# A change to a kernel

A Trainium2 kernel in raw Bass. Each change is traced through the code before it is run; then its result is given, and at the end why.

## The reference

~~~python
import numpy as np
import jax
import jax.numpy as jnp
def _softmax(x, axis=-1):
    return jax.nn.softmax(x, axis=axis)
def _gelu(x):
    return jax.nn.gelu(x, approximate=True)
def _silu(x):
    return jax.nn.silu(x)
def _sigmoid(x):
    return jax.nn.sigmoid(x)
def _layernorm(x, axis=-1, eps=1e-5):
    m = jnp.mean(x, axis=axis, keepdims=True)
    v = jnp.var(x, axis=axis, keepdims=True)
    return (x - m) / jnp.sqrt(v + eps)
def _scatter_add(tgt, idx, src, axis=0):
    return tgt.at[idx].add(src)
def _segment_sum(src, seg, n):
    return jax.ops.segment_sum(src, seg, n)
kernel_name = 'mk_adj_preln_d1_adj_128_438da9'
def setup_inputs(seed: int = 0):
    np.random.seed(seed)
    _w = jnp.asarray
    def _rec_inputs():
        import jax
        import jax.numpy as jnp
        _gk = jax.random.key(seed)
        x = 0.0002279 + 0.9999 * jax.random.normal(jax.random.fold_in(_gk, 1), (8192, 128), jnp.float32)
        _a = jax.random.bernoulli(jax.random.fold_in(_gk, 2), 0.000488281, (8192, 8192))
        adj = _a.astype(jnp.int32)
        return x, adj
    x, adj = _rec_inputs()
    def _L0_gnn_setup():
        import jax, jax.numpy as jnp
        import numpy as np
        N, D = (8192, 128)
        key = jax.random.key(seed)
        k1, k2, k3 = jax.random.split(key, 3)
        adj = jax.random.randint(k1, (N, N), 0, 2, dtype=jnp.int32)
        emb = jax.random.normal(k2, (N, D), dtype=jnp.float32)
        attn = jax.random.normal(k3, (2 * D, 1), dtype=jnp.float32)
        return {'adj': adj, 'emb': emb, 'attn': attn}
    _L0_gnn_all = _L0_gnn_setup()
    _L0_gnn_in = {k: v for k, v in _L0_gnn_all.items() if k in ('attn', )}
    del _L0_gnn_all
    return {
        "x": x,
        "adj": adj,
        "L0_gnn_attn": _L0_gnn_in["attn"],
    }
def reference(x, adj, L0_gnn_attn):
    import jax
    import jax.numpy as jnp
    def _L0_gnn_ref(adj, emb, attn):
        import jax, jax.numpy as jnp
        import numpy as np
        N, D = (8192, 128)
        d = emb.shape[1]
        s_i = emb @ attn[:d]
        s_j = emb @ attn[d:]
        e = jax.nn.leaky_relu(s_i + s_j.T, negative_slope=0.2)
        neg_inf = jnp.float32(-1000000000.0)
        e = e + jnp.where(adj > 0, jnp.float32(0.0), neg_inf)
        alpha = jax.nn.softmax(e, axis=1)
        return alpha @ emb
    h = jnp.maximum(_layernorm(x, axis=-1), 0.0)
    x = x + _L0_gnn_ref(adj, h, L0_gnn_attn)
    return x
_drawn_inputs = setup_inputs
def setup_inputs(seed=0):
    import zlib
    import numpy as np
    out = dict(_drawn_inputs(seed))
    spreads = {}
    factors = {}
    for name, (base, spread) in spreads.items():
        noise = np.random.default_rng([zlib.crc32(name.encode()), seed]).standard_normal(out[name].shape)
        drawn = base * np.exp(spread * noise) if base else spread * noise
        out[name] = jnp.asarray(drawn.astype(out[name].dtype))
    for name, factor in factors.items():
        out[name] = (out[name] * factor).astype(out[name].dtype)
    return out
~~~

## The kernel

This version passes the check below. Parts that the changes do not touch are left out, as marked.

~~~python
import concourse.bass as bass
from concourse import mybir
from contextlib import ExitStack
def graph_attention_kernel(nc: bass.Bass, x: bass.AP, adj: bass.AP, attn: bass.AP, out: bass.AP):
    fp32, bf16, i32 = mybir.dt.float32, mybir.dt.bfloat16, mybir.dt.int32
    ALU = mybir.AluOpType
    ACT = mybir.ActivationFunctionType
    AX = mybir.AxisListType
    ds = bass.ds
    P = 128
    N, D = x.shape
    TILES = N // P
    PAIRS = TILES // 2
    HALF = N // 2
    CHUNKS = 8
    WORDS = N // CHUNKS
    BANK = 512
    BANKS = WORDS // BANK
    QUARTERS = 4
    PART = WORDS // QUARTERS
    CAND = 8 * QUARTERS
    CODES = CAND * CHUNKS
    BIAS = (2 ** CHUNKS - 1) * WORDS // 2
    MANTISSA = 23
    INDEX = 10
    EXPONENT = 255 << MANTISSA
    FIRST = (127 + INDEX) * WORDS - 1
    EMPTY = WORDS - 0.5
    SKIP = float(2 ** 20)
    COLS = D + 4
    ONE, SJ, SI, ROW = D, D + 1, D + 2, D + 3
    REC = CAND + 2
    SLOTS = 12
    OWN = 4
    SEG = 8
    SEGS = PAIRS // SEG
    DEEP = 16
    CLOSING = 3
    BODY = PAIRS - CLOSING
    DEEP_PARTS = (3, 3, 3, 3, 4)
    DEEP_MIX = 6
    FAR = float(2 * N)
    MASKED = -1.0e9
    NOTHING = -1.0e30
    EPS = 1e-5
    CALM = 31.99
    XC = 4
    XT = TILES // XC
    RING = 3
    IDS = 4
    DC = 32
    DW = N // DC
    DB = DW // P
    LONE = 4
    EARLY = 23
    FIRST_STEP = EARLY + 1
    LAST = 1
    LONE_CAP = (64, 32)
    LONE_PARTS = (4, 2)
    LONE_TILES = (slice(0, 2 * EARLY), slice(2 * EARLY, TILES))
    LONE_BUFS = 3
    DEAD = 40
    table = nc.dram_tensor("h_table", [N + 1, COLS], fp32).ap()
# ... lines 64 to 68 left out
    with ctx:
        def sb(name, shape, dt):
            return ctx.enter_context(nc.sbuf_tensor(name, shape, dt))
        def pb(name, shape, dt):
            return ctx.enter_context(nc.psum_tensor(name, shape, dt))
        def sem(name):
            return ctx.enter_context(nc.semaphore(name))
# ... lines 76 to 92 left out
        before = sb("before", [P, P], bf16)
        ones = sb("ones", [P, P], bf16)
        prior = sb("prior", [P, 2, 2], bf16)
# ... lines 96 to 145 left out
        score_m = sb("score_m", [P, DEEP], fp32)
# ... lines 147 to 168 left out
        def end(size, dt):
            at = taken[0]
            taken[0] += size
            return adj_ring[:, 1, at:at + size].bitcast(dt)
# ... lines 173 to 180 left out
        def early(size, dt):
            at = early_taken[0]
            early_taken[0] += size
            return early_x[:, at:at + size].bitcast(dt)
# ... lines 185 to 280 left out
        near_m_in = sem("near_m_in")
        scoring_m = sem("scoring_m")
# ... lines 283 to 325 left out
        FIND = 14
        FLAG = 6
        SCORE = 6
        MIX = 18
        FIND_M = 13
        SCORE_M = 4
        MIX_M = 18
        SIZING = 11
        LONE_MARK = 6
        LONE_HOT = 8
        LONE_IDS = 6
        FAR_STEPS = 11
        MIXES = {p: [p - 2] for p in range(2, PAIRS)}
# ... lines 339 to 346 left out
            def load_pair(p):
                for s in range(4):
                    if p > 0:
                        sp.wait_ge(signed, 4 * p + s - 3)
                    sp.dma_start(adj_ring[:, s, :], adj_t[2 * p + s // 2, :, (s % 2) * HALF:(s % 2 + 1) * HALF]) \
                        .then_inc(adj_in[s], 16)
            def store_pair(g):
                sp.wait_ge(pair_mixed, g + 1)
                sp.dma_start(out_t[:, 2 * g:2 * g + 2, :], mixed[:, g % 2, :, :]).then_inc(stored[g % 2], 16)
# ... lines 356 to 378 left out
        def _(pool):
# ... lines 380 to 385 left out
            pool.wait_ge(consts, 1)
            nc.gpsimd.memset(place_w[32:64, :], 1.0 / 32)
            nc.gpsimd.iota(place[0:32, :], pattern=[[1, WORDS // 32], [0, 32]], base=0, channel_multiplier=0,
                           allow_small_or_imprecise_dtypes=True)
            nc.gpsimd.iota(place[32:64, :], pattern=[[0, WORDS // 32], [1, 32]], base=0, channel_multiplier=0,
                           allow_small_or_imprecise_dtypes=True).then_inc(consts, 1)
            pool.wait_ge(consts, 2)
            for c in range(CHUNKS):
                nc.gpsimd.affine_select(out=pack_w[:, c, :], in_=pack_w[:, c, :], compare_op=ALU.not_equal,
                                        fill=float(2 ** c * WORDS // 2), base=0, pattern=[[-1, P]],
                                        channel_multiplier=1)
            nc.gpsimd.affine_select(out=ident[:, :], in_=ident[:, :], compare_op=ALU.not_equal, fill=1.0,
                                    base=0, pattern=[[-1, P]], channel_multiplier=1)
            nc.gpsimd.affine_select(out=before[:, :], in_=ones[:, :], compare_op=ALU.is_gt, fill=0.0,
                                    base=0, pattern=[[1, P]], channel_multiplier=-1).then_inc(consts, 1)
            nc.gpsimd.memset(near[:, :, :, :], 0.0).then_inc(near_zeroed, 1)
            for c in range(CHUNKS):
                nc.gpsimd.memset(code_mask[:, c:c + 1], 2 ** c * WORDS + WORDS - 1)
            nc.gpsimd.memset(fill[:, :], SKIP)
            nc.gpsimd.memset(floor[:, :, :], EMPTY)
            nc.gpsimd.memset(fresh[:, :], 0.0)
            nc.gpsimd.iota(entry[:, :], pattern=[[1, P]], base=-int(FAR), channel_multiplier=0,
                           allow_small_or_imprecise_dtypes=True)
            nc.gpsimd.iota(tile_no[:, :], pattern=[[1, TILES]], base=1, channel_multiplier=0,
                           allow_small_or_imprecise_dtypes=True)
            nc.gpsimd.iota(row_far[:, :], pattern=[[1, TILES]], base=int(FAR), channel_multiplier=TILES,
                           allow_small_or_imprecise_dtypes=True)
            nc.gpsimd.iota(h_all[:, :, ROW], pattern=[[1, TILES]], base=1, channel_multiplier=TILES,
                           allow_small_or_imprecise_dtypes=True)
            nc.gpsimd.memset(near_m[:, :, :], 0.0)
            nc.gpsimd.memset(x_m[:, :], 0.0).then_inc(near_zeroed, 1)
            pool.wait_ge(near_zeroed, 2)
            nc.gpsimd.memset(fill[:, 0:1], float(WORDS // 2))
            nc.gpsimd.memset(fill[:, 2 * OWN:2 * OWN + 1], float(WORDS // 2))
            nc.gpsimd.memset(floor[:, 0, 0:1], -1.0)
            nc.gpsimd.memset(floor[:, 2, 0:1], -1.0)
            nc.gpsimd.memset(fresh[:, 0:1], NOTHING).then_inc(consts, 1)
            last = slice((XC - 1) * XT, TILES)
            pool.wait_ge(scaled, 2 * XC)
            for t in range((XC - 1) * XT, TILES):
                nc.gpsimd.tensor_scalar(h_all[:, t, 0:D], x_all[:, t, :], rstd[:, t:t + 1], shift[:, t:t + 1],
                                        ALU.mult, ALU.add).then_inc(pool_scaled, 1)
            pool.wait_ge(pool_scaled, XT)
            nc.gpsimd.tensor_scalar(h_all[:, last, 0:D], h_all[:, last, 0:D], 0.0, None, ALU.max).then_inc(h_last, 1)
            for c in range(XC):
                pool.wait_ge(scores_ready, 2 * c + 2)
                pool.dma_start(table_t[:, c * XT:(c + 1) * XT, :], h_all[:, c * XT:(c + 1) * XT, :]) \
                    .then_inc(table_out, 16)
            pool.wait_ge(h_mean_ready, 2)
            pool.dma_start(table[0:1, :], mean_row).then_inc(table_out, 16)
            pool.wait_ge(table_out, 16 * (XC + 1))
            last_code = pool.to_reg(N)
            last_row = pool.to_reg(N - 1)
            pool.sem_inc(far_free, 1)
            def gather_pair(p):
                pool.wait_ge(near_id_ready, p + 1)
                if p >= RING:
                    pool.wait_ge(pair_mixed, p - RING + 1)
                for k in range(SLOTS):
                    pool.indirect_dma_start(
                        out=near[:, p % RING, k, :], out_offset=None, in_=table,
                        in_offset=bass.IndirectOffsetOnAxis(ap=near_id[:, p % IDS, k:k + 1], axis=0),
                        bounds_check=last_code, oob_is_err=False).then_inc(near_in[p % RING], 16)
            def gather_m(m, slots):
                if slots[0] == 0:
                    pool.wait_ge(id_m_ready, m + 1)
                    if m > 0:
                        pool.wait_ge(mixed_m_ready, m)
                    pool.indirect_dma_start(
                        out=x_m[:, :], out_offset=None, in_=x,
                        in_offset=bass.IndirectOffsetOnAxis(ap=row_m[:, m % 2:m % 2 + 1], axis=0),
                        bounds_check=last_row, oob_is_err=False).then_inc(x_m_in, 16)
                for k in slots:
                    pool.indirect_dma_start(
                        out=near_m[:, k, :], out_offset=None, in_=table,
                        in_offset=bass.IndirectOffsetOnAxis(ap=id_m[:, k:k + 1], axis=0),
                        bounds_check=last_code, oob_is_err=False).then_inc(near_m_in, 16)
            def store_m(m):
                pool.wait_ge(mixed_m_ready, m + 1)
                for e in range(2):
                    pool.wait_ge(stored[e], 16 * (m + 1) * SEG // 2)
                pool.indirect_dma_start(
                    out=out, out_offset=bass.IndirectOffsetOnAxis(ap=row_m[:, m % 2:m % 2 + 1], axis=0),
                    in_=mixed_m[:, 0, :], in_offset=None,
                    bounds_check=last_row, oob_is_err=False).then_inc(stored_m, 16)
            def load_lone(b):
                pool.wait_ge(lone_id_ready[b], 1)
                pool.indirect_dma_start(
                    out=lone_x[b], out_offset=None, in_=x,
                    in_offset=bass.IndirectOffsetOnAxis(ap=lone_id[b][:, 0:1], axis=0),
                    bounds_check=last_row, oob_is_err=False).then_inc(lone_x_in[b], 16)
            def store_lone(b):
                pool.wait_ge(lone_out_ready[b], 1)
                for e in range(2):
                    pool.wait_ge(stored[e], 16 * (((EARLY, PAIRS)[b] + 1 - e) // 2))
                pool.indirect_dma_start(
                    out=out, out_offset=bass.IndirectOffsetOnAxis(ap=lone_id[b][:, 0:1], axis=0),
                    in_=lone_out[b], in_offset=None,
                    bounds_check=last_row, oob_is_err=False).then_inc(lone_stored[b], 16)
            for p in range(PAIRS):
                gather_pair(p)
                if p == FIRST_STEP + 2:
                    load_lone(0)
                m = p // SEG - 1
                if m >= 0 and p % SEG < len(DEEP_PARTS):
                    at = sum(DEEP_PARTS[:p % SEG])
                    gather_m(m, range(at, at + DEEP_PARTS[p % SEG]))
                if m >= 0 and p % SEG == DEEP_MIX:
                    store_m(m)
                if p == FIRST_STEP + 3 + LONE_PARTS[0] - 1:
                    store_lone(0)
            load_lone(LAST)
            gather_m(SEGS - 1, range(0, DEEP))
            pool.wait_ge(sizes_ready, 2)
            tiles = pool.value_load(far_tiles[0:1, 0:1], min_val=1, max_val=TILES)
            parts = pool.value_load(far_parts[0:1, 0:1], min_val=1, max_val=DC)
            for e in range(2):
                pool.wait_ge(stored[e], 16 * PAIRS // 2)
            with pool.Fori(0, tiles) as t:
                with pool.Fori(0, parts) as c:
                    pool.wait_ge(far_out_ready, DC * t + c + 1)
                    pool.sem_inc(pool_passed, 1)
                    pool.indirect_dma_start(
                        out=out, out_offset=bass.IndirectOffsetOnAxis(ap=far_id[:, 0:1], axis=0),
                        in_=far_out, in_offset=None,
                        bounds_check=last_row, oob_is_err=False).then_inc(far_stored, 16)
                    pool.wait_ge(far_stored, 16 * DC * t + 16 * c + 16)
                    pool.sem_inc(far_free, 1)
            store_m(SEGS - 1)
            store_lone(LAST)
            pool.wait_ge(stored_m, 16 * SEGS)
            pool.wait_ge(lone_stored[0], 16)
            pool.wait_ge(lone_stored[LAST], 16)
        @block.scalar
        def _(act):
            act.wait_ge(consts, 1)
            def sign_tile(t, halves=(0, 1)):
                for h in halves:
                    n = 2 * t + h
                    act.wait_ge(adj_in[n % 4], 16 * (n // 4) + 16)
                    if n >= 4:
                        act.wait_ge(packed, n - 3)
                    nc.scalar.activation(sign_ring[:, n % 4, :], adj_ring[:, n % 4, :], ACT.Sign, bias=half_neg[:, :],
                                         accum_out=degree[:, t, h:h + 1]).then_inc(signed, 1)
            def root_quarter(c):
                cs = slice(c * XT, (c + 1) * XT)
                act.wait_ge(setup, 8 * c + 8)
                nc.scalar.activation(rstd[:, cs], var[:, cs], ACT.Sqrt).then_inc(std_ready, 1)
            def relu_quarter(c):
                act.wait_ge(scaled, 2 * c + 2)
                for t in range(c * XT, (c + 1) * XT):
                    nc.scalar.activation(h_all[:, t, 0:D], x_all[:, t, :], ACT.Relu,
                                         bias=shift[:, t:t + 1], scale=rstd[:, t:t + 1]).then_inc(h_ready, 1)
            def exp_pair(g):
                act.wait_ge(below_ready, g + 1)
                nc.scalar.activation(weight[:, g % 2, :], below[:, g % 2, :], ACT.Exp).then_inc(weight_ready, 1)
            def exp_m(m):
                act.wait_ge(below_m_ready, m + 1)
                nc.scalar.activation(weight_m[:, :], below_m[:, :], ACT.Exp, accum_out=total_m[:, :]) \
                    .then_inc(weight_m_ready, 1)
            def write_diagonals(g):
                i = g - BODY
                act.wait_ge(weight_d_ready, i + 1)
                if i >= 2:
                    act.wait_ge(closing_ready, i - 1)
                for k in range(4 * OWN):
                    nc.scalar.activation(diagonal[:, i % 2, k, :], ident[:, :], ACT.Copy,
                                         scale=weight_d[:, i, k:k + 1]).then_inc(diagonal_ready, 1)
            def close_pair(g):
                act.wait_ge(closing_ready, g - BODY + 1)
                act.wait_ge(stored[g % 2], 16 * (g // 2))
                nc.scalar.activation(mixed[:, g % 2, :, :].rearrange("p a d -> p (a d)"), closing[g - BODY], ACT.Copy) \
                    .then_inc(pair_mixed, 1)
            def store_pair(g):
                act.wait_ge(pair_mixed, g + 1)
                act.dma_start(out_t[:, 2 * g:2 * g + 2, :], mixed[:, g % 2, :, :]).then_inc(stored[g % 2], 16)
            root_quarter(0)
            root_quarter(1)
            relu_quarter(0)
            root_quarter(2)
            root_quarter(3)
            relu_quarter(1)
            sign_tile(0)
            relu_quarter(2)
            sign_tile(1)
            def exp_lone(b, c):
                part = lone_p[b][c % len(lone_p[b])]
                act.wait_ge(lone_masked[b], c + 1)
                nc.scalar.activation(part, part, ACT.Exp).then_inc(lone_exp[b], 1)
            def exp_step(p):
                for g in MIXES.get(p, []):
                    exp_pair(g)
                m = p // SEG - 1
                if m >= 0 and p % SEG == DEEP_MIX - 1:
                    exp_m(m)
                if FIRST_STEP <= p - 1 < FIRST_STEP + LONE_PARTS[0]:
                    exp_lone(0, p - 1 - FIRST_STEP)
            for p in range(1, PAIRS):
                sign_tile(2 * p, (0,))
                exp_step(p - 1)
                sign_tile(2 * p, (1,))
                sign_tile(2 * p + 1)
            exp_step(PAIRS - 1)
            act.wait_ge(signed, 4 * PAIRS)
            write_diagonals(BODY)
            exp_pair(BODY + 1)
            close_pair(BODY)
            write_diagonals(BODY + 1)
            close_pair(BODY + 1)
            store_pair(BODY + 1)
            for c in range(LONE_PARTS[LAST]):
                exp_lone(LAST, c)
            exp_pair(BODY + 2)
            write_diagonals(BODY + 2)
            close_pair(BODY + 2)
            store_pair(BODY + 2)
            act.wait_ge(sizes_ready, 2)
            tiles = act.value_load(far_tiles[0:1, 0:1], min_val=1, max_val=TILES)
            parts = act.value_load(far_parts[0:1, 0:1], min_val=1, max_val=DC)
            with act.Fori(0, tiles) as t:
                with act.Fori(0, parts) as c:
                    act.wait_ge(far_neg_ready, DC * t + c + 1)
                    act.sem_inc(act_passed, 1)
                    nc.scalar.activation(far_p, far_masked, ACT.Exp, bias=far_neg[:, :]).then_inc(far_exp, 1)
                    nc.scalar.activation(far_scale[:, :], far_old[:, :], ACT.Exp, bias=far_neg[:, :]) \
                        .then_inc(far_exp, 1)
                    act.wait_ge(far_turned, DC * t + c + 1)
                    act.sem_inc(act_passed, 1)
                    nc.scalar.activation(far_pt, far_u, ACT.Copy).then_inc(far_pt_ready, 1)
            exp_m(SEGS - 1)
        @block.vector
        def _(dve):
            nc.vector.memset(h_all[:, :, ONE:ONE + 1], 1.0).then_inc(ones_ready, 1)
            def stats_quarter(c):
                cs = slice(c * XT, (c + 1) * XT)
                m = 8 * c
                dve.wait_ge(x_in[c], 16)
                for t in range(c * XT, (c + 1) * XT):
                    nc.vector.bn_stats(out=stats[:, t, :], in_=x_all[:, t, :]).then_inc(stat_done, 1)
                dve.wait_ge(stat_done, (c + 1) * XT)
                nc.vector.tensor_tensor(mean[:, cs], stats[:, cs, 1], stats[:, cs, 4], ALU.add).then_inc(setup, 1)
                nc.vector.tensor_tensor(gap[:, cs], stats[:, cs, 1], stats[:, cs, 4], ALU.subtract).then_inc(setup, 1)
                nc.vector.tensor_tensor(var[:, cs], stats[:, cs, 2], stats[:, cs, 5], ALU.add).then_inc(setup, 1)
                dve.wait_ge(setup, m + 3)
                nc.vector.tensor_tensor(gap[:, cs], gap[:, cs], gap[:, cs], ALU.mult).then_inc(setup, 1)
                nc.vector.tensor_scalar(mean[:, cs], mean[:, cs], 0.5, None, ALU.mult).then_inc(setup, 1)
                nc.vector.tensor_scalar(var[:, cs], var[:, cs], 1.0 / D, EPS, ALU.mult, ALU.add).then_inc(setup, 1)
                dve.wait_ge(setup, m + 6)
                nc.vector.tensor_scalar(gap[:, cs], gap[:, cs], 0.25, None, ALU.mult).then_inc(setup, 1)
                dve.wait_ge(setup, m + 7)
                nc.vector.tensor_tensor(var[:, cs], var[:, cs], gap[:, cs], ALU.add).then_inc(setup, 1)
            def scale_quarter(c):
                cs = slice(c * XT, (c + 1) * XT)
                dve.wait_ge(std_ready, c + 1)
                nc.vector.reciprocal(rstd[:, cs], rstd[:, cs]).then_inc(scaled, 1)
                dve.wait_ge(scaled, 2 * c + 1)
                nc.vector.scalar_tensor_tensor(shift[:, cs], mean[:, cs], -1.0, rstd[:, cs], ALU.mult, ALU.mult) \
                    .then_inc(scaled, 1)
            def score_quarter(c, a):
                if c == 0 and a == 0:
                    dve.wait_ge(attn_in, 16)
                    dve.wait_ge(near_zeroed, 1)
                if c < XC - 1:
                    dve.wait_ge(h_ready, (c + 1) * XT)
                else:
                    dve.wait_ge(h_last, 1)
                if c > 0:
                    dve.wait_ge(scores_ready, 2 * c + a - 1)
                prods = products[:, a * XT * D:(a + 1) * XT * D].rearrange("p (t d) -> p t d", d=D)
                nc.vector.tensor_tensor(
                    prods, h_all[:, c * XT:(c + 1) * XT, 0:D],
                    attn_b[:, a * D:(a + 1) * D].unsqueeze(1).broadcast_to([P, XT, D]), ALU.mult) \
                    .then_inc(products_ready, 1)
                dve.wait_ge(products_ready, 2 * c + a + 1)
                nc.vector.tensor_reduce(h_all[:, c * XT:(c + 1) * XT, (SI, SJ)[a]], prods, AX.X, ALU.add) \
                    .then_inc(scores_ready, 1)
            def max_tile(t):
                p = t // 2
                dve.wait_ge(packed, 2 * t + 2)
                if t % 2 == 0 and p >= 2:
                    dve.wait_ge(listed, p - 1)
                for q in range(QUARTERS):
                    last = nc.vector.max(out=cand[:, p % 2, t % 2, 8 * q:8 * q + 8],
                                         in_=words[t % 3][:, q * PART:(q + 1) * PART])
                last.then_inc(maxed, 1)
            best_f = best[:, :, :].rearrange("p g k -> p (g k)")
            floor_f = floor[:, :, :].rearrange("p g k -> p (g k)")
            def find_pair(p):
                f = FIND * p
                e = p % 2
                dve.wait_ge(maxed, 2 * p + 2)
                nc.vector.tensor_copy(cand_i[:, :, :], cand[:, e, :, 0:CAND]).then_inc(find, 1)
                least = cand[:, e, :, 0:CAND].rearrange("p a (q k) -> p a q k", k=8)[:, :, :, 7]
                nc.vector.tensor_reduce(fullest[:, :], least, AX.X, ALU.max).then_inc(find, 1)
                nc.vector.tensor_copy(cand[:, e, :, CAND:REC], h_all[:, 2 * p:2 * p + 2, SI:ROW + 1]).then_inc(find, 1)
                dve.wait_ge(find, f + 1)
                nc.vector.tensor_tensor(
                    codes[:, :, :, :].rearrange("p a w c -> p (a w) c"),
                    cand_i[:, :, :].rearrange("p a w -> p (a w)").unsqueeze(2).broadcast_to([P, 2 * CAND, CHUNKS]),
                    code_mask[:, :].unsqueeze(1).broadcast_to([P, 2 * CAND, CHUNKS]), ALU.bitwise_and) \
                    .then_inc(find, 1)
                dve.wait_ge(find, f + 4)
                nc.vector.max(out=best_f[:, 0:8], in_=codes[:, 0, :, :].rearrange("p w c -> p (w c)"))
                nc.vector.max(out=best_f[:, 8:16], in_=codes[:, 1, :, :].rearrange("p w c -> p (w c)")) \
                    .then_inc(find, 1)
                dve.wait_ge(find, f + 5)
                nc.vector.tensor_scalar(floor[:, 3::-2, ::-1], best[:, 1::2, :], EMPTY, None, ALU.max).then_inc(find, 1)
                dve.wait_ge(find, f + 6)
                nc.vector.tensor_tensor(invalid[:, p % IDS, :], best_f[:, :], floor_f[:, :], ALU.is_lt) \
                    .then_inc(find, 1)
                dve.wait_ge(find, f + 7)
                nc.vector.tensor_tensor(best[:, 1, :], best[:, 1, :], best[:, 3, ::-1], ALU.max).then_inc(find, 1)
                dve.wait_ge(find, f + 8)
                nc.vector.scalar_tensor_tensor(unused[:, :], best_f[:, 0:SLOTS], EMPTY, fill[:, :],
                                               ALU.is_lt, ALU.mult).then_inc(find, 1)
                nc.vector.tensor_scalar(chunk[:, :], best_f[:, 0:SLOTS].bitcast(i32), MANTISSA, INDEX,
                                        ALU.arith_shift_right, ALU.logical_shift_left).then_inc(find, 1)
                dve.wait_ge(find, f + 10)
                nc.vector.tensor_scalar(power[:, :], best_f[:, 0:SLOTS].bitcast(i32), EXPONENT, None,
                                        ALU.bitwise_and).then_inc(find, 1)
                nc.vector.tensor_tensor(unused[:, :], unused[:, :], best_f[:, 0:SLOTS], ALU.add).then_inc(find, 1)
                dve.wait_ge(find, f + 11)
                nc.vector.scalar_tensor_tensor(offset[:, :], chunk[:, :], -float(FIRST), power[:, :].bitcast(fp32),
                                               ALU.add, ALU.subtract).then_inc(find, 1)
                dve.wait_ge(find, f + 13)
                nc.vector.tensor_tensor(near_id[:, p % IDS, :], offset[:, :], unused[:, :], ALU.add) \
                    .then_inc(near_id_ready, 1)
                nc.vector.tensor_reduce(missing[:, :], invalid[:, p % IDS, :].rearrange("p (a k) -> p a k", a=2),
                                        AX.X, ALU.add).then_inc(find, 1)
            def flag_pair(p):
# ... lines 716 to 735 left out
                nc.vector.tensor_scalar(flag[:, p % 2, :], listable[:, ts], 0.0, None, ALU.is_lt) \
                    .then_inc(flagging, 1)
                if p % SEG == 0:
                    nc.vector.memset(prior[:, p % 2, 0:1], 0.0).then_inc(flagging, 1)
                else:
# ... lines 741 to 745 left out
            def key_pair(p):
                ts = slice(2 * p, 2 * p + 2)
                dve.wait_ge(ranked, p + 1)
                nc.vector.scalar_tensor_tensor(key[:, ts], flag[:, p % 2, :], -FAR, place_at, ALU.mult, ALU.add) \
                    .then_inc(keyed, 1)
                dve.wait_ge(keyed, p + 1)
                for a in range(2):
                    nc.vector.tensor_scalar(one_hot[:, p % 2, a, :], entry[:, :], key[:, 2 * p + a:2 * p + a + 1],
                                            None, ALU.is_equal).then_inc(hot_ready, 1)
# ... lines 755 to 785 left out
            def score_pair(g):
                s = SCORE * g
                e = g % RING
                own = 2 * OWN
                dve.wait_ge(near_in[e], 16 * SLOTS * (g // RING) + 16 * SLOTS)
                nc.vector.tensor_scalar(score[:, 0:own], near[:, e, 0:own, SJ], h_all[:, 2 * g, SI:SI + 1], None,
                                        ALU.add).then_inc(scoring, 1)
                nc.vector.tensor_scalar(score[:, own:own + OWN], near[:, e, own:SLOTS, SJ],
                                        h_all[:, 2 * g + 1, SI:SI + 1], None, ALU.add).then_inc(scoring, 1)
                nc.vector.tensor_scalar(score[:, own + OWN:2 * own], near[:, e, own - 1:OWN - 1:-1, SJ],
                                        h_all[:, 2 * g + 1, SI:SI + 1], None, ALU.add).then_inc(scoring, 1)
                dve.wait_ge(scoring, s + 3)
                nc.vector.scalar_tensor_tensor(valid_score[:, :], invalid[:, g % IDS, :], NOTHING, score[:, :],
                                               ALU.mult, ALU.add).then_inc(scoring, 1)
                dve.wait_ge(scoring, s + 4)
                nc.vector.scalar_tensor_tensor(leaky[:, :], valid_score[:, :], 0.2, valid_score[:, :],
                                               ALU.mult, ALU.max).then_inc(scoring, 1)
                dve.wait_ge(scoring, s + 5)
                leaky_k = leaky[:, :].rearrange("p (a k) -> p a k", a=2)
                nc.vector.tensor_reduce(top[:, :], leaky_k, AX.X, ALU.max).then_inc(scoring, 1)
                dve.wait_ge(scoring, s + 6)
                nc.vector.tensor_tensor(below[:, g % 2, :].rearrange("p (a k) -> p a k", a=2), leaky_k,
                                        top[:, :].unsqueeze(2).broadcast_to([P, 2, own]), ALU.subtract) \
                    .then_inc(below_ready, 1)
            def add_pair(g):
                m = MIX * g
                e = g % RING
                own = 2 * OWN
                dve.wait_ge(weight_ready, g + 1)
                weight_k = weight[:, g % 2, :].rearrange("p (a k) -> p a k", a=2)
                nc.vector.tensor_reduce(total[:, :], weight_k, AX.X, ALU.add).then_inc(mixing, 1)
                dve.wait_ge(mixing, m + 1)
                nc.vector.reciprocal(inv[:, :], total[:, :]).then_inc(mixing, 1)
                dve.wait_ge(mixing, m + 2)
                nc.vector.tensor_tensor(weight_n[:, :].rearrange("p (a k) -> p a k", a=2), weight_k,
                                        inv[:, :].unsqueeze(2).broadcast_to([P, 2, own]), ALU.mult) \
                    .then_inc(mixing, 1)
                dve.wait_ge(mixing, m + 3)
                if g >= 2:
                    dve.wait_ge(stored[g % 2], 16 * (g // 2))
                done = 3
                for k in range(own):
                    for a in range(2):
                        slot = k if a == 0 else own + k if k < OWN else SLOTS - 1 - k
                        acc = mixed[:, g % 2, a, :]
                        base = x_all[:, 2 * g + a, :] if k == 0 else acc
                        if k > 0:
                            dve.wait_ge(mixing, m + done - 1)
                        ins = nc.vector.scalar_tensor_tensor(
                            acc, near[:, e, slot, 0:D], weight_n[:, a * own + k:a * own + k + 1], base,
                            ALU.mult, ALU.add)
                        final = k == own - 1 and a == 1
                        ins.then_inc(pair_mixed if final else mixing, 1)
                        done += 1
                assert done - 1 == MIX
            def weigh_pair(g):
                m = MIX * BODY + 2 * (g - BODY)
                dve.wait_ge(weight_ready, g + 1)
                weight_k = weight[:, g % 2, :].rearrange("p (a k) -> p a k", a=2)
                nc.vector.tensor_reduce(total[:, :], weight_k, AX.X, ALU.add).then_inc(mixing, 1)
                dve.wait_ge(mixing, m + 1)
                nc.vector.reciprocal(inv[:, :], total[:, :]).then_inc(mixing, 1)
                dve.wait_ge(mixing, m + 2)
                nc.vector.tensor_tensor(weight_d[:, g - BODY, :].rearrange("p (a k) -> p a k", a=2), weight_k,
                                        inv[:, :].unsqueeze(2).broadcast_to([P, 2, 2 * OWN]), ALU.mult) \
                    .then_inc(weight_d_ready, 1)
            def find_deep(m):
                f = FIND_M * m
                dve.wait_ge(listed, SEG * m + SEG)
                if m > 1:
                    dve.wait_ge(stored_m, 16 * (m - 1))
# ... lines 857 to 888 left out
                nc.vector.tensor_tensor(id_m[:, :], offset_m[:, :], absent_m[:, :], ALU.add).then_inc(id_m_ready, 1)
            def score_deep(m):
                s = SCORE_M * m
                dve.wait_ge(near_m_in, 16 * DEEP * (m + 1))
                nc.vector.tensor_scalar(score_m[:, :], near_m[:, :, SJ], si_m[:, 0:1], None, ALU.add) \
                    .then_inc(scoring_m, 1)
                dve.wait_ge(scoring_m, s + 1)
                nc.vector.scalar_tensor_tensor(valid_m[:, :], unused_m[:, :], NOTHING, score_m[:, :],
                                               ALU.mult, ALU.add).then_inc(scoring_m, 1)
                dve.wait_ge(scoring_m, s + 2)
                nc.vector.scalar_tensor_tensor(leaky_m[:, :], valid_m[:, :], 0.2, valid_m[:, :], ALU.mult, ALU.max) \
                    .then_inc(scoring_m, 1)
                dve.wait_ge(scoring_m, s + 3)
                nc.vector.tensor_reduce(top_m[:, :], leaky_m[:, :], AX.X, ALU.max).then_inc(scoring_m, 1)
                dve.wait_ge(scoring_m, s + 4)
                nc.vector.tensor_scalar(below_m[:, :], leaky_m[:, :], top_m[:, 0:1], None, ALU.subtract) \
                    .then_inc(below_m_ready, 1)
            def add_deep(m):
                s = MIX_M * m
                dve.wait_ge(weight_m_ready, m + 1)
                nc.vector.reciprocal(inv_m[:, :], total_m[:, :]).then_inc(mixing_m, 1)
                dve.wait_ge(mixing_m, s + 1)
                nc.vector.tensor_scalar(weight_nm[:, :], weight_m[:, :], inv_m[:, 0:1], None, ALU.mult) \
                    .then_inc(mixing_m, 1)
                dve.wait_ge(mixing_m, s + 2)
                dve.wait_ge(x_m_in, 16 * m + 16)
                if m > 0:
                    dve.wait_ge(stored_m, 16 * m)
                for k in range(DEEP):
                    acc = mixed_m[:, k % 2, :]
                    if k == 1:
                        ins = nc.vector.tensor_scalar(acc, near_m[:, k, 0:D], weight_nm[:, k:k + 1], None, ALU.mult)
                    else:
                        if k > 1:
                            dve.wait_ge(mixing_m, s + 1 + k)
                        ins = nc.vector.scalar_tensor_tensor(
                            acc, near_m[:, k, 0:D], weight_nm[:, k:k + 1], x_m[:, :] if k == 0 else acc,
                            ALU.mult, ALU.add)
                    ins.then_inc(mixing_m, 1)
                dve.wait_ge(mixing_m, s + MIX_M)
                nc.vector.tensor_tensor(mixed_m[:, 0, :], mixed_m[:, 0, :], mixed_m[:, 1, :], ALU.add) \
                    .then_inc(mixed_m_ready, 1)
# ... lines 931 to 997 left out
                                               ALU.add, ALU.add).then_inc(lone_id_ready[b], 1)
                dve.wait_ge(lone[b], n + 5)
                nc.vector.tensor_scalar(lone_max[b], lone_max_leaky[b], MASKED, None, ALU.add).then_inc(lone[b], 1)
            def lone_part(b, c):
                lt = TILES // LONE_PARTS[b]
                ts = slice(c * lt, (c + 1) * lt)
                form = [P, lt, LONE_CAP[b]]
                part = lone_p[b][c % len(lone_p[b])]
                tiled = part.rearrange("p (t e) -> p t e", e=LONE_CAP[b])
                if c >= len(lone_p[b]):
                    dve.wait_ge(lone_summed[b], c - len(lone_p[b]) + 1)
                nc.vector.tensor_tensor(tiled, lone_si_b[b].unsqueeze(1).broadcast_to(form),
                                        h_all[:, ts, SJ].unsqueeze(2).broadcast_to(form), ALU.add) \
                    .then_inc(lone_masking[b], 1)
                dve.wait_ge(lone_masking[b], 2 * c + 1)
                nc.vector.scalar_tensor_tensor(part, part, 0.2, part, ALU.mult, ALU.max).then_inc(lone_masking[b], 1)
                if c == 0:
                    dve.wait_ge(lone[b], LONE_MARK + LONE_HOT + LONE_IDS)
                dve.wait_ge(lone_masking[b], 2 * c + 2)
                nc.vector.scalar_tensor_tensor(tiled, tiled, MASKED, lone_max[b].unsqueeze(1).broadcast_to(form),
                                               ALU.add, ALU.subtract).then_inc(lone_masked[b], 1)
            def lone_add(c):
                n = LONE_MARK + LONE_HOT + LONE_IDS
                acc = lone_acc[0:LONE_CAP[0], :]
                dve.wait_ge(lone_summed[0], c + 1)
                if c == 0:
                    nc.vector.tensor_copy(acc, lone_sum[0]).then_inc(lone[0], 1)
                else:
                    dve.wait_ge(lone[0], n + c)
                    nc.vector.tensor_tensor(acc, acc, lone_sum[0], ALU.add).then_inc(lone[0], 1)
            def lone_end(b):
                n = LONE_MARK + LONE_HOT + LONE_IDS + (LONE_PARTS[0], 0)[b]
                e = LONE_CAP[b]
                total = (lone_acc[0:e, :], lone_sum[b])[b]
                if b == 0:
                    dve.wait_ge(lone[0], n)
                else:
                    dve.wait_ge(lone_summed[b], LONE_PARTS[b])
                nc.vector.reciprocal(lone_inv[b][0:e, :], total[:, ONE:ONE + 1]).then_inc(lone[b], 1)
                dve.wait_ge(lone_x_in[b], 16)
                dve.wait_ge(lone[b], n + 1)
                nc.vector.scalar_tensor_tensor(lone_out[b][0:e, :], total[:, 0:D], lone_inv[b][0:e, 0:1],
                                               lone_x[b][0:e, :], ALU.mult, ALU.add).then_inc(lone_out_ready[b], 1)
            def lone_begin(p):
                if 0 <= p - FIRST_STEP - 3 < LONE_PARTS[0]:
                    lone_add(p - FIRST_STEP - 3)
                if p == FIRST_STEP + 3 + LONE_PARTS[0] - 1:
                    lone_end(0)
            def lone_step(p):
                if p == FIRST_STEP - 2:
                    lone_mark(0)
                if p == FIRST_STEP - 1:
                    lone_compact(0)
                if p == FIRST_STEP:
                    lone_bounds(0)
            def lone_close(p):
                if 0 <= p - FIRST_STEP < LONE_PARTS[0]:
                    lone_part(0, p - FIRST_STEP)
            stats_quarter(0)
            stats_quarter(1)
            scale_quarter(0)
            scale_quarter(1)
            stats_quarter(2)
            stats_quarter(3)
            scale_quarter(2)
            scale_quarter(3)
            for c in range(XC):
                for a in range(2):
                    score_quarter(c, a)
            dve.wait_ge(scores_ready, 2 * XC)
            nc.vector.tensor_reduce(extreme[:, 0:1], h_all[:, :, SJ], AX.X, ALU.max).then_inc(extreme_ready, 1)
            nc.vector.tensor_reduce(extreme[:, 1:2], h_all[:, :, SJ], AX.X, ALU.min, negate=True) \
                .then_inc(extreme_ready, 1)
            dve.wait_ge(h_summed, 1)
            nc.vector.memset(mean_row[:, D:COLS], 0.0).then_inc(h_mean_ready, 1)
            nc.vector.tensor_scalar(mean_row[:, 0:D], listing[0:1, 0:D], 1.0 / N, None, ALU.mult) \
                .then_inc(h_mean_ready, 1)
            dve.wait_ge(consts, 4)
            max_tile(0)
            dve.wait_ge(extreme_turned, 1)
            nc.vector.tensor_reduce(extreme_t[:, :], rank[0:2, 0:P], AX.X, ALU.max).then_inc(extreme_t_ready, 1)
            max_tile(1)
            find_pair(0)
            dve.wait_ge(extreme_spread, 1)
            nc.vector.tensor_scalar(most[:, :], rank[:, 128:129], -1.0, CALM, ALU.mult, ALU.add) \
                .then_inc(bounds_ready, 1)
            nc.vector.tensor_scalar(least_si[:, :], rank[:, 129:130], 1.0, -5.0 * CALM, ALU.mult, ALU.add) \
                .then_inc(bounds_ready, 1)
            nc.vector.tensor_copy(top_sj[:, :], rank[:, 128:129]).then_inc(bounds_ready, 1)
            dve.wait_ge(bounds_ready, 3)
            nc.vector.tensor_scalar(above[:, :], h_all[:, :, SI], most[:, 0:1], None, ALU.is_gt) \
                .then_inc(bounds_ready, 1)
            dve.wait_ge(bounds_ready, 4)
            nc.vector.scalar_tensor_tensor(wild[:, :], h_all[:, :, SI], least_si[:, 0:1], above[:, :],
                                           ALU.is_lt, ALU.max).then_inc(bounds_ready, 1)
            flag_pair(0)
            for p in range(1, PAIRS):
                mixes = MIXES.get(p, [])
                m = p // SEG - 1
                lone_begin(p)
                if m >= 0 and p % SEG == DEEP_MIX:
                    add_deep(m)
                max_tile(2 * p)
                for g in mixes:
                    score_pair(g)
                key_pair(p - 1)
                max_tile(2 * p + 1)
                find_pair(p)
                flag_pair(p)
                if m >= 0 and p % SEG == 0:
                    find_deep(m)
                if p == PAIRS - 1:
                    lone_mark(LAST)
                    key_pair(p)
                    weigh_pair(BODY)
                    lone_compact(LAST)
                    score_pair(BODY + 1)
                    find_deep(SEGS - 1)
                    weigh_pair(BODY + 1)
                    mark_severe()
                    lone_bounds(LAST)
                    for c in range(LONE_PARTS[LAST]):
                        lone_part(LAST, c)
                    size_loop()
                    dve.sem_inc(far_used, 1)
                    break
                lone_step(p)
                for g in mixes:
                    add_pair(g)
                if m >= 0 and p % SEG == DEEP_MIX - 1:
                    score_deep(m)
                lone_close(p)
            score_pair(BODY + 2)
            weigh_pair(BODY + 2)
            dve.wait_ge(sizes_ready, 2)
            tiles = dve.value_load(far_tiles[0:1, 0:1], min_val=1, max_val=TILES)
            parts = dve.value_load(far_parts[0:1, 0:1], min_val=1, max_val=DC)
            dve.wait_ge(sizing, SIZING)
            with dve.Fori(0, tiles) as t:
                with dve.Fori(0, parts) as c:
                    def step(k):
                        dve.wait_ge(far_step, FAR_STEPS * DC * t + FAR_STEPS * c + k)
                        dve.sem_inc(dve_passed, 1)
                    dve.wait_ge(far_free, DC * t + c + 1)
                    dve.sem_inc(dve_passed, 1)
                    dve.wait_ge(far_h_in, 16 * DC * t + 16 * c + 16)
                    dve.sem_inc(dve_passed, 1)
                    nc.vector.tensor_scalar(far_sj[:, :], far_h[:, :, SJ], 0.0, None, ALU.add) \
                        .then_inc(far_own_ready, 1)
                    nc.vector.tensor_scalar(far_si[:, :], h_all[:, ds(t, 1), SI], 0.0, None, ALU.add) \
                        .then_inc(far_step, 1)
                    nc.vector.tensor_scalar(far_id[:, :], far_rows[:, ds(t, 1)], 0.0, None, ALU.add) \
                        .then_inc(far_step, 1)
                    nc.vector.tensor_scalar(far_old[:, :], far_run[:, :], fresh[:, ds(c, 1)], None, ALU.add) \
                        .then_inc(far_step, 1)
                    dve.wait_ge(far_adj_in, 16 * DC * t + 16 * c + 16)
                    dve.sem_inc(dve_passed, 1)
                    nc.vector.tensor_scalar(far_pen, far_adj, 0.0, MASKED, ALU.is_le, ALU.mult).then_inc(far_masked_out, 1)
                    step(3)
                    dve.wait_ge(far_spread, DC * t + c + 1)
                    dve.sem_inc(dve_passed, 1)
                    nc.vector.tensor_scalar(far_raw, far_t, far_si[:, 0:1], None, ALU.add).then_inc(far_step, 1)
                    step(4)
                    nc.vector.scalar_tensor_tensor(far_leaky, far_raw, 0.2, far_raw, ALU.mult, ALU.max) \
                        .then_inc(far_step, 1)
                    step(5)
                    dve.wait_ge(far_masked_out, DC * t + c + 1)
                    dve.sem_inc(dve_passed, 1)
                    nc.vector.tensor_tensor(far_masked, far_leaky, far_pen, ALU.add).then_inc(far_step, 1)
                    step(6)
                    nc.vector.tensor_reduce(far_part[:, :], far_masked, AX.X, ALU.max).then_inc(far_step, 1)
                    step(7)
                    nc.vector.tensor_tensor(far_new[:, :], far_part[:, :], far_old[:, :], ALU.max).then_inc(far_step, 1)
                    step(8)
                    nc.vector.tensor_scalar(far_neg[:, :], far_new[:, :], -1.0, None, ALU.mult) \
                        .then_inc(far_neg_ready, 1)
                    nc.vector.tensor_scalar(far_run[:, :], far_new[:, :], 0.0, None, ALU.add).then_inc(far_step, 1)
                    dve.wait_ge(far_summed, DC * t + c + 1)
                    dve.sem_inc(far_used, 1)
                    nc.vector.scalar_tensor_tensor(far_acc, far_acc, far_scale[:, 0:1], far_sum,
                                                   ALU.mult, ALU.add).then_inc(far_step, 1)
                    step(10)
                    nc.vector.reciprocal(far_inv[:, :], far_acc[:, ONE:ONE + 1]).then_inc(far_step, 1)
                    step(11)
                    dve.wait_ge(far_x_in, 16 * DC * t + 16 * c + 16)
                    dve.sem_inc(dve_passed, 1)
                    nc.vector.scalar_tensor_tensor(far_out, far_acc[:, 0:D], far_inv[:, 0:1], far_x,
                                                   ALU.mult, ALU.add).then_inc(far_out_ready, 1)
            score_deep(SEGS - 1)
            add_deep(SEGS - 1)
            lone_end(LAST)
        @block.tensor
        def _(pe):
            pe.wait_ge(consts, 3)
            def sum_quarter(c):
                if c < XC - 1:
                    pe.wait_ge(h_ready, (c + 1) * XT)
                else:
                    pe.wait_ge(h_last, 1)
                for t in range(c * XT, (c + 1) * XT):
                    last = nc.tensor.matmul(listing[0:1, 0:D], h_all[:, t, ONE:ONE + 1], h_all[:, t, 0:D],
                                            start=(t == 0), stop=(t == TILES - 1))
                if c == XC - 1:
                    last.then_inc(h_summed, 1)
            def pack_tile(t):
                at = words[t % 3]
                if t >= 3:
                    pe.wait_ge(maxed, t - 2)
                for k in range(BANKS):
                    nc.tensor.matmul(at[:, k * BANK:(k + 1) * BANK], place_w[:, :],
                                     place[:, k * BANK:(k + 1) * BANK], start=True, stop=False)
                for c in range(CHUNKS):
                    h, o = c // (CHUNKS // 2), (c % (CHUNKS // 2)) * WORDS
                    n = 2 * t + h
                    if c % (CHUNKS // 2) == 0:
                        pe.wait_ge(signed, n + 1)
                    for k in range(BANKS):
                        last = nc.tensor.matmul(at[:, k * BANK:(k + 1) * BANK], pack_w[:, c, :],
                                                sign_ring[:, n % 4, o + k * BANK:o + (k + 1) * BANK],
                                                start=False, stop=(c == CHUNKS - 1))
                    if c % (CHUNKS // 2) == CHUNKS // 2 - 1:
                        last.then_inc(packed, 1)
            def rank_pair(p):
                e = p % 2
                pe.wait_ge(flags_ready, p + 1)
                if p > 0:
                    pe.wait_ge(keyed, p)
                if p >= FIRST_STEP - 1:
                    pe.wait_ge(lone[0], LONE_MARK + LONE_HOT)
                if p >= FIRST_STEP:
                    pe.wait_ge(lone_id_ready[0], 1)
# ... lines 1229 to 1233 left out
            def list_pair(p):
                pe.wait_ge(hot_ready, 2 * p + 2)
                if p % SEG == 0 and p > 0:
                    pe.wait_ge(find_m, FIND_M * (p // SEG))
                for a in range(2):
                    last = nc.tensor.matmul(listing[:, 0:REC], one_hot[:, p % 2, a, :], cand[:, p % 2, a, :],
                                            start=(p % SEG == 0 and a == 0), stop=(p % SEG == SEG - 1 and a == 1))
                last.then_inc(listed, 1)
            def mix_pair(g):
# ... lines 1243 to 1272 left out
            def lone_matmuls(b, c):
                e = LONE_CAP[b]
                lt = TILES // LONE_PARTS[b]
                part = lone_p[b][c % len(lone_p[b])]
                pe.wait_ge(lone_exp[b], c + 1)
                if b == 0 and c > 0:
                    pe.wait_ge(lone[b], LONE_MARK + LONE_HOT + LONE_IDS + c)
                first, final = b == 0 or c == 0, b == 0 or c == LONE_PARTS[b] - 1
                for k in range(lt):
                    last = nc.tensor.matmul(lone_sum[b], part[:, k * e:(k + 1) * e], h_all[:, c * lt + k, 0:ONE + 1],
                                            start=(first and k == 0), stop=(final and k == lt - 1))
                last.then_inc(lone_summed[b], 1)
            pe.wait_ge(ones_ready, 1)
# ... lines 1286 to 1355 left out
_INS = ['x', 'adj', 'L0_gnn_attn']
_OUTS = [((8192, 128), 'float32')]
def kernel(**inputs):
# ... lines 1359 to 1364 left out
    for name in _INS:
        a = _np.ascontiguousarray(inputs[name])
        arrays[f"in_{name}_dram"] = a
        args.append(nc.dram_tensor(f"in_{name}_dram", a.shape, _mybir.dt.from_np(a.dtype), kind="ExternalInput").ap())
    for i, (shape, dtype) in enumerate(_OUTS):
        dt = _mybir.dt.from_np(_np.dtype(dtype))
        args.append(nc.dram_tensor(f"out_{i}_dram", shape, dt, kind="ExternalOutput").ap())
# ... lines 1372 to 1375 left out
~~~

## The check

Each version is built for the chip and then run in the instruction-level simulator with its race detector on. The run must end, and the outputs must be finite and agree with the reference within bounds. A version can fail by a data race, a semaphore race, a deadlock, NaN or inf, wrong values, a read of memory that it has not written, or a refusal by the build. The simulator fills memory that was never written with NaN and refuses most reads of bytes that still belong to an earlier tile.

## Change 1, to the kernel above

~~~diff
--- before.py
+++ after.py
@@ -483,6 +483,8 @@
                     in_=lone_out[b], in_offset=None,
                     bounds_check=last_row, oob_is_err=False).then_inc(lone_stored[b], 16)
             for p in range(PAIRS):
+                if p >= SEG and p % SEG == DEEP_MIX + 1:
+                    store_m(p // SEG - 1)
                 gather_pair(p)
                 if p == FIRST_STEP + 2:
                     load_lone(0)
@@ -490,8 +492,6 @@
                 if m >= 0 and p % SEG < len(DEEP_PARTS):
                     at = sum(DEEP_PARTS[:p % SEG])
                     gather_m(m, range(at, at + DEEP_PARTS[p % SEG]))
-                if m >= 0 and p % SEG == DEEP_MIX:
-                    store_m(m)
                 if p == FIRST_STEP + 3 + LONE_PARTS[0] - 1:
                     store_lone(0)
             load_lone(LAST)
@@ -576,7 +576,7 @@
                 for g in MIXES.get(p, []):
                     exp_pair(g)
                 m = p // SEG - 1
-                if m >= 0 and p % SEG == DEEP_MIX - 1:
+                if m >= 0 and p % SEG == DEEP_MIX:
                     exp_m(m)
                 if FIRST_STEP <= p - 1 < FIRST_STEP + LONE_PARTS[0]:
                     exp_lone(0, p - 1 - FIRST_STEP)
@@ -1095,11 +1095,13 @@
                 mixes = MIXES.get(p, [])
                 m = p // SEG - 1
                 lone_begin(p)
-                if m >= 0 and p % SEG == DEEP_MIX:
+                if m >= 0 and p % SEG == DEEP_MIX + 1:
                     add_deep(m)
                 max_tile(2 * p)
                 for g in mixes:
                     score_pair(g)
+                if m >= 0 and p % SEG == DEEP_MIX:
+                    score_deep(m)
                 key_pair(p - 1)
                 max_tile(2 * p + 1)
                 find_pair(p)
~~~

### Trace

1. The hunks in order.
 - Pool: `store_m` moves from after `gather_pair(p)` at p%8==6 to before `gather_pair(p)` at p%8==7. It touches `mixed_m_ready`, `stored`, `stored_m`, `row_m` and `mixed_m`.
 - Scalar: `exp_m(m)` moves from step 5 to step 6 of a segment. It touches `below_m_ready`, `below_m`, `weight_m` and `total_m`.
 - Vector: `add_deep(m)` moves from step 6 to step 7, and a call `score_deep(m)` is added at step 6, between `score_pair` and `key_pair`. It touches `near_m_in`, `scoring_m`, `score_m`, `valid_m`, `leaky_m`, `top_m` and `below_m`.

2. Constants: N=8192, TILES=64, PAIRS=32, SEG=8, SEGS=4, DEEP_MIX=6. In the loops m is 0, 1, 2 for p = 8..15, 16..23, 24..31. Segment 3 is gathered, scored and stored after the loops.

3. Pool move. Does `store_m` before `gather_pair` make a cycle? At p=15 the pool waits `mixed_m_ready` ≥ 1, which `add_deep(0)` gives at the start of vector trip 15. `gather_pair(15)` needs `near_id_ready` ≥ 16, from `find_pair(15)` later in that same trip, so the store's wait is met earlier. At p=31, `mixed_m_ready` ≥ 3 comes before the `break`, and `stored[e]` ≥ 192 concerns pairs 0..23, which were mixed by trip 25. `find_deep(3)` waits for `stored_m` ≥ 32, given by the stores at p=15 and p=23. No cycle shows.

4. Scalar move. Is `weight_m_ready` reachable for `add_deep(2)` at vector trip 31? `exp_step(30)` runs in scalar trip 31, after `sign_tile(62, (0,))`: n=124, so `packed` ≥ 121, meaning the first half of tile 60, which needs `maxed` ≥ 58. Vector trip 30 has already produced 62 increments. `exp_pair(28)` needs `below_ready` ≥ 29, given at vector trip 30. The wait is met.

5. Does `add_deep` at step 7 still find its inputs? `near_m` and `x_m` are refilled by `gather_m(m+1, ...)`, whose first part waits `mixed_m_ready` ≥ m+1. That increment comes from the last instruction of `add_deep(m)`, so the overwrite stays behind the reads.

6. How many times is `score_deep(m)` called? The new lines add it at `p % SEG == DEEP_MIX`. The lines at the end of the loop, `if m >= 0 and p % SEG == DEEP_MIX - 1:` then `score_deep(m)`, appear in no hunk and remain. Segment 0 is therefore scored at p=13 and again at p=14.

7. First call, m=0, s=0. `near_m_in` ≥ 256; each of four instructions increments `scoring_m`, with waits 1, 2, 3, 4 between producer and consumer. It ends with `scoring_m` = 4 and `below_m_ready` = 1.

8. Second call at p=14, still s=0. The write of `score_m` will raise `scoring_m` to 5, but the following `dve.wait_ge(scoring_m, s + 1)` asks for 1 and has long been met. The next instruction reads `score_m` with no wait on that write. The same holds for `valid_m`, `leaky_m` and `top_m`: waits for 2, 3, 4 against a count of at least 4. Does vector queue order cover it? The Trainium skill's VectorE page states that the DRAIN does not make a same-engine read-after-write safe and names the semaphore as one remedy. These reads are unordered on every schedule.

9. Is `below_m` also exposed across engines? `exp_m(0)` waits `below_m_ready` ≥ 1, met by the call at p=13. It sits behind `exp_pair(12)`, whose `below_ready` ≥ 13 comes from `score_pair(12)`, just before the second `score_deep(0)`. The scalar read of `below_m` can then overlap the vector's second write to it. Nothing printed orders the two.

10. Later segments. m=1 begins with `scoring_m` = 8 and waits for 5..8, all already met, so even its first call is unguarded. After three segments `below_m_ready` is 6, so the closing `exp_m(3)`, which waits for 4, is not held for `score_deep(3)` and may read stale scores. Surplus counts only loosen `wait_ge`, so they cause no hang.

11. Left-out lines of `find_deep` and `mix_pair` do not bear on this: the four waits and the buffers between them are printed in full.

12. Weighing: the unguarded read of `score_m` at p=14 comes first and is certain. The overlap on `below_m` between scalar and vector follows, and stale values or miscounted semaphores come after. The forecast is a report of a data race.

Verdict before the run: it fails with a data race (chance of passing: 3 in 100).

### Result

The version failed with a data race.

~~~text
RaceCondition: Single-core race (core 0)
READ(score_m) without proper synchronization with prior op WRITE(score_m) which is DVE instruction #947, but this READ is only synchronized with DVE instructions through #945.
Prior Instruction I-3420 : DVE TensorScalarPtr wait:S[near_m_in]>=256 out=[dt.float32@score_m_set:[[16, 128], [1, 16]]] in=[dt.float32@near_m_set+129:[[2112, 128], [132, 16]], dt.float32@si_m_set:[[1, 128], [1, 1]]] op0=AluOpType.add reverse0=False op1=AluOpType.bypass reverse1=False apply_transpose=False is_tensor_scalar_addr=False is_scalar_tensor_tensor=False is_tensor_tensor_scan=False negate_second_output=False  update:S[scoring_m]++1
Current Instruction I-3422 : DVE TensorScalarPtr wait:S[scoring_m]>=1 out=[dt.float32@valid_m_set:[[16, 128], [1, 16]]] in=[dt.float32@unused_m_set:[[16, 128], [1, 16]], -1000000000000000000000000000000, dt.float32@score_m_set:[[16, 128], [1, 16]]] op0=AluOpType.mult reverse0=False op1=AluOpType.add reverse1=False apply_transpose=False is_tensor_scalar_addr=False is_scalar_tensor_tensor=True is_tensor_tensor_scan=False negate_second_output=False  update:S[scoring_m]++1
~~~

## Trying a fix

Steps 6 and 8 found it: I-3420 is the second `score_deep(0)` writing `score_m`, and I-3422 reads it behind `scoring_m` ≥ 1, already met. The repair must leave one call per segment; the one at `DEEP_MIX - 1` goes, since the change moves scoring later.

~~~diff
--- before.py
+++ after.py
@@ -1127,6 +1127,4 @@
                 for g in mixes:
                     add_pair(g)
-                if m >= 0 and p % SEG == DEEP_MIX - 1:
-                    score_deep(m)
                 lone_close(p)
             score_pair(BODY + 2)
~~~

With one call per segment, `scoring_m` starts at 4m and `below_m_ready` ends at m + 1, so each wait again names its producer. The remaining call runs at step 6; `exp_m` follows in scalar trip 7 and `add_deep` opens vector trip 7, ahead of the pool's `store_m`. The tightest place is p=31, where `add_deep(2)` must precede the `break`; it does. Left-out lines carry a small risk of a stall. Chance of passing: 93 in 100.

The patched version passed the check.

The run confirms that the patched version passes with one `score_deep(m)` call per segment; it was not run on a chip. The patch cures the fault: each `scoring_m` wait again counts the write before it. It adds no wait and keeps the moved scoring, exponential, `add_deep` and store. It gives up only the call at step 5, which the move was to replace. Deleting the added call instead would also leave one call per segment, with the scoring back at step 5; that was not run.

## Why change 1 failed

The rule is the message's own: a read needs synchronization with the prior write. The VectorE page of the Trainium skill agrees, since the DRAIN does not make a same-engine read-after-write safe. Before the change the waits did this, because the single call per segment raised `scoring_m` by exactly `SCORE_M = 4`.

A chip could give wrong output too (not run). The reported read would find equal values from the first call, but from m=1 every `scoring_m` wait is already met at the start of the call. That includes the one before `top_m[:, 0:1]`, a `tensor_reduce` result used as a per-partition scalar, the case the page measured as stale. `exp_m(3)` can also use an earlier segment's `below_m`.

The trace in hindsight. The forecast before the first run was right. Step 6 decided it by noticing that the old call appears in no hunk, and step 8 named the exact pair of accesses.

The second fault, in steps 9 and 10 (scalar `exp_m` against `below_m`), was not reported, because the run stopped earlier. The patched version does not have it: `below_m_ready` rises once per segment again. Its pass, with the moved store, exponential and `add_deep` kept, agrees with the conclusions of steps 3, 4 and 5. Step 11 sets the left-out lines aside soundly, as all four waits are printed.

To carry over. When a diff moves a call to a routine whose waits are absolute counts, check that the old call is gone, or that the counts allow for both calls. A second call with the same index finds the waits on the routine's own counter already met, and its increments shift all later counts.
